# A change to a kernel

A Trainium2 kernel in Tile. Each change is traced through the code before it is run; then its result is given, and at the end why.

## The kernel

This version passes the check below. Lines that stand in the diff are not repeated here, as marked.

~~~python
from contextlib import ExitStack
import concourse.bass as bass
import concourse.tile as tile
from concourse import mybir
from concourse._compat import with_exitstack
from concourse.masks import make_identity
F32 = mybir.dt.float32
BF16 = mybir.dt.bfloat16
FP8 = mybir.dt.float8e4
I32 = mybir.dt.int32
U8 = mybir.dt.uint8
AF = mybir.ActivationFunctionType
ALU = mybir.AluOpType
AX = mybir.AxisListType
PSUM = bass.MemoryType.PSUM
DRAM = bass.MemoryType.DRAM
EPS = 1e-5
MAGIC = 12582912.0
@with_exitstack
def flamingo_gated_layer(
# ... lines 21 to 26 stand in the diff
    g_ffn: bass.AP,
    wqT: bass.AP,
    wkvT: bass.AP,
    w1T: bass.AP,
    b1: bass.AP,
    w2T: bass.AP,
    b2: bass.AP,
    out: bass.AP,
):
    nc = tc.nc
    class Ordered:
        def __init__(self, engine):
            self.engine = engine
        def __getattr__(self, name):
            build = getattr(self.engine, name)
            return lambda *args, **kw: tc.keep_in_program_order(build(*args, **kw))
    pe, dve, act = Ordered(nc.tensor), Ordered(nc.vector), Ordered(nc.scalar)
    gp, sp = Ordered(nc.gpsimd), Ordered(nc.sync)
    P = 128
    B, S, D = x.shape
    CY, M = ctxT.shape[1], ctxT.shape[2]
    F = w1T.shape[1]
    NT = B * S
    NQ = 2
    CP = S // NQ
    H, DH = 16, 32
    HG = P // DH
    NG = H // HG
    NKC = 6
    KC = M // NKC
    MH = M // 2
    NDC, NYC, NFC = D // P, CY // P, F // P
    assert NQ * CP == S and NKC * KC == M and KC <= P and NT % P == 0
    const = ctx.enter_context(tc.tile_pool(name="const", bufs=1))
# ... lines 61 to 66 stand in the diff
    nc.vector.tensor_copy(identb, ident)
    ones = const.tile([P, P], F32, name="ones")
    nc.vector.memset(ones, 1.0)
    gates = const.tile([P, 2], F32, name="gates")
    sp.dma_start(gates[:, 0:1], g_xattn.partition_broadcast(P))
    sp.dma_start(gates[:, 1:2], g_ffn.partition_broadcast(P))
    tg = const.tile([P, 2], F32, name="tg")
    nc.scalar.activation(tg, gates, AF.Tanh)
    mask_u8 = const.tile([CP, B, NQ], U8, name="mask_u8")
    sp.dma_start(mask_u8, maskT)
    qscale = const.tile([CP, B, NQ], F32, name="qscale")
    nc.vector.tensor_copy(qscale, mask_u8)
    nc.vector.tensor_scalar(qscale, qscale, DH ** -0.5, None, ALU.mult)
    w1q = wts.tile([P, NDC, F], FP8, name="w1q")
    w2q = wts.tile([P, NFC, D], FP8, name="w2q")
    wmean = const.tile([P, 2], F32, name="wmean")
    wscale = const.tile([P, 2], F32, name="wscale")
    magic = const.tile([P, 1], F32, name="magic")
    nc.vector.memset(magic, -MAGIC)
# ... lines 86 to 98 stand in the diff
    def pool(name, bufs, space=None):
        kw = {} if space is None else {"space": space}
        return es.enter_context(tc.tile_pool(name=name, bufs=bufs, **kw))
    wp = pool("wqkv", 1)
    yp = pool("y", 2)
# ... lines 104 to 110 stand in the diff
    smp = pool("small", 2)
    HB, XG = 2, 2
    hp = pool("h", HB)
    xgp = pool("xg", XG)
    smf = pool("smallf", 3)
    fp = pool("f", 1)
    ps_s = pool("ps_s", 1, PSUM)
    ps_m = pool("ps_m", 4, PSUM)
    wq_sb = wp.tile([P, NDC, D], F32, name="wq_sb")
    wkv_sb = wp.tile([P, NYC, 2 * D], F32, name="wkv_sb")
    ones3 = wp.tile([P, P], BF16, name="ones3")
    dve.memset(ones3, 1.0)
    nbs = [wp.tile([CP, NQ, HG, DH], BF16, name=f"nb{i}") for i in range(2)]
    for nb in nbs:
        gp.memset(nb, 0.0)
# ... lines 126 to 147 stand in the diff
            for t in range(NQ):
                dve.bn_stats(st[:, t, :], x_of[b][:, t, :])
                dve.bn_aggr(mv[:, t, :], st[:, t, :])
        def scale():
# ... lines 152 to 183 stand in the diff
        def piece(half):
            pk = ps_m.tile([P, 512], F32, tag="m", name=f"pk_{b}_{g}_{half}")
            for c in range(NYC):
                pe.matmul(
                    pk[:, :MH], wkv_sb[:, c, g * P : (g + 1) * P],
                    y_of[b][:, c, half * MH : (half + 1) * MH],
                    start=(c == 0), stop=(c == NYC - 1),
                )
            act.copy(kT[:, half * MH : (half + 1) * MH], pk[:, :MH])
        return [lambda h=h: piece(h) for h in range(2)]
    def v_piece(b, hv, i, only=None):
        if (b, hv) not in v_of:
            v_of[b, hv] = vp.tile([KC, NKC, D // 2], F32, tag="v", name=f"v_{b}_{hv}")
        v = v_of[b, hv]
        cols = slice(D + hv * D // 2, D + (hv + 1) * D // 2)
        pv = ps_m.tile([P, 2, D // 2], F32, tag="m", name=f"pv_{b}_{hv}_{i}_{only}")
        part = slice(0, 2) if only is None else slice(only, only + 1)
        for a in range(2)[part]:
            kc = 2 * i + a
            for c in range(NYC):
                pe.matmul(
                    pv[:KC, a, :], y_of[b][:, c, kc * KC : (kc + 1) * KC], wkv_sb[:, c, cols],
                    start=(c == 0), stop=(c == NYC - 1),
                )
        to = v[:, 2 * i : 2 * i + 2, :]
        if i % 2:
            dve.tensor_copy(to[:, part], pv[:KC, part])
        else:
            act.copy(to[:, part], pv[:KC, part])
    MQ = M // 3
    TAKES = [
        [(0, 0, 2 * MQ, 0)],
        [(0, 2 * MQ, M, 0), (1, 0, MQ, MQ)],
        [(1, MQ, M, 0)],
    ]
    def maxima(b, g, i):
        qT, kT = q_of[b], k_of[b, g]
        if i == 0:
            mx_of[b, g] = smp.tile([CP, HG, 4], F32, tag="mx", name=f"mx_{b}_{g}")
        mx = mx_of[b, g]
        s = ps_s.tile([P, HG, 512], F32, tag="s", name=f"sm_{b}_{g}_{i}")
        for t, lo, hi, col in TAKES[i]:
            for j in range(HG):
                rows = slice(j * DH, (j + 1) * DH)
                pe.matmul(
                    s[:CP, j, col : col + hi - lo],
                    qT[rows, g, t * CP : (t + 1) * CP], kT[rows, lo:hi],
                    start=True, stop=True,
                )
        if i == 1:
            dve.tensor_reduce(
                mx[:, :, 1:3], s[:CP, :, : 2 * MQ].rearrange("p j (a n) -> p j a n", a=2),
                AX.X, ALU.max,
            )
        else:
            at = 3 * (i // 2)
            dve.tensor_reduce(
                mx[:, :, at : at + 1], s[:CP, :, : 2 * MQ].unsqueeze(2), AX.X, ALU.max
            )
    def minus_max(n):
        b, g = steps[n]
        nb = nbs[n % 2]
        w = smp.tile([CP, NQ, HG, 3], F32, tag="nm", name=f"nm_{b}_{g}")
        dve.tensor_reduce(
            w[:, :, :, 0].rearrange("p t j -> p j t"),
            mx_of.pop((b, g)).rearrange("p j (t a) -> p j t a", a=2), AX.X, ALU.max, negate=True,
        )
        for i in range(3):
            with nc.allow_low_precision(reason="the three parts add up to the maximum exactly"):
                dve.tensor_reduce(nb[:, :, :, i], w[:, :, :, : i + 1], AX.X, ALU.add)
            if i < 2:
                dve.tensor_reduce(
                    w[:, :, :, i + 1], nb[:, :, :, i : i + 1], AX.X, ALU.add, negate=True
                )
    def turn_max(n):
        b, g = steps[n]
        pn = ps_m.tile([P, NQ, CP], BF16, tag="m", name=f"pn_{b}_{g}")
        for t in range(NQ):
            pe.transpose(
                pn[:, t, :], nbs[n % 2][:, t].rearrange("p j r -> p (j r)"), identb[:CP, :CP]
            )
        nT = smp.tile([P, S], BF16, tag="nT", name=f"nT_{b}_{g}")
        act.copy(nT, pn.rearrange("p t n -> p (t n)"))
        nT_of[b, g] = nT
    def weights(b, g, u):
        qT, kT, nT = q_of[b], k_of[b, g], nT_of[b, g]
        s = ps_s.tile([P, HG, 512], F32, tag="s", name=f"se_{b}_{g}_{u}")
        for j in range(HG):
            pe.matmul(
                s[:KC, j, : 2 * S].rearrange("p (i n) -> p i n", i=2),
                ones3[j * DH : j * DH + 3, :KC],
                nT[j * DH : j * DH + 3, :].unsqueeze(1).to_broadcast([3, 2, S]),
                start=True, stop=False,
            )
        for i in range(2):
            c = 2 * u + i
            for j in range(HG):
                rows = slice(j * DH, (j + 1) * DH)
                pe.matmul(
                    s[:KC, j, i * S : (i + 1) * S],
                    kT[rows, c * KC : (c + 1) * KC], qT[rows, g, :],
                    start=False, stop=(i == 1),
                )
        p = pp.tile([KC, HG, 2, S], F32, tag="p", name=f"p_{b}_{g}_{u}")
        act.activation(p.rearrange("p j i n -> p j (i n)"), s[:KC, :, : 2 * S], AF.Exp)
        p_of[b, g, u] = p
        if u == 0:
            acc_of[b, g] = accp.tile([KC, HG, S], F32, tag="acc", name=f"acc_{b}_{g}")
        acc = acc_of[b, g]
        if u == 0:
            gp.tensor_tensor(acc, p[:, :, 0, :], p[:, :, 1, :], ALU.add)
        else:
            for i in range(2):
                gp.tensor_tensor(acc, acc, p[:, :, i, :], ALU.add)
    def values(b, g):
        po = ps_m.tile([P, 512], F32, tag="m", name=f"po_{b}_{g}")
        po_of[b, g] = po
        v = v_of[b, g // 2]
        for c in range(NKC):
            for j in range(HG):
                at = ((g % 2) * HG + j) * DH
                pe.matmul(
                    po[j * DH : (j + 1) * DH, :S], v[:, c, at : at + DH],
                    p_of[b, g, c // 2][:, j, c % 2, :],
                    start=(c == 0), stop=(c == NKC - 1),
                )
    def sums(b, g):
        po, acc = po_of[b, g], acc_of.pop((b, g))
        for j in range(HG):
            pe.matmul(
                po[j * DH : (j + 1) * DH, S : 2 * S], ones[:KC, :DH], acc[:, j, :],
                start=True, stop=True,
            )
        oT = smp.tile([P, 2 * S], F32, tag="oT", name=f"oT_{b}_{g}")
        act.copy(oT, po[:, : 2 * S])
        po_of[b, g] = oT
    def finish(b, g):
        oT = po_of.pop((b, g))
        pyt = ps_m.tile([P, 2, NQ, P], F32, tag="m", name=f"pyt_{b}_{g}")
        for a in range(2):
            for t in range(NQ):
                at = a * S + t * CP
                pe.transpose(pyt[:CP, a, t, :], oT[:, at : at + CP], ident)
        rd = smp.tile([CP, NQ, HG], F32, tag="rd", name=f"rd_{b}_{g}")
        dve.reciprocal(
            rd, pyt[:CP, 1].rearrange("p t (j d) -> p t j d", j=HG)[:, :, :, 0]
        )
        yo = smp.tile([CP, NQ, P], F32, tag="yo", name=f"yo_{b}_{g}")
        dve.tensor_tensor(
            yo.rearrange("p t (j d) -> p t j d", j=HG),
            pyt[:CP, 0].rearrange("p t (j d) -> p t j d", j=HG),
            rd.unsqueeze(3).to_broadcast([CP, NQ, HG, DH]),
            ALU.mult,
# ... lines 337 to 346 stand in the diff
        tot = const.tile([P, 2], F32, name="wtot")
        held = {}
        def fetch(which, i, tag):
            wl = hp.tile([P, F // 2], F32, tag="h", name=f"{tag}_{which}_{i}")
            if which == 0:
                c, h = divmod(i, NW // NDC)
                n = F * NDC // NW
                sp.dma_start(wl, w1T[c * P : (c + 1) * P, h * n : (h + 1) * n])
                held[tag, which, i] = wl, w1q[:, c, h * n : (h + 1) * n]
                return
            k = NFC // NW
            sp.dma_start(
                wl.rearrange("p (k d) -> p k d", k=k),
                w2T[i * k * P : (i + 1) * k * P, :].rearrange("(k p) d -> p k d", p=P),
            )
            held[tag, which, i] = wl, w2q[:, i * k : (i + 1) * k, :].rearrange("p k d -> p (k d)")
        def add_up(which, i):
            wl, _ = held.pop(("wa", which, i))
            dve.tensor_reduce(
                parts[:, which, i : i + 1], wl, AX.X, ALU.add, apply_absolute_value=True
            )
        def mean():
            dve.tensor_reduce(tot, parts, AX.X, ALU.add)
            pm = ps_m.tile([P, 512], F32, tag="m", name="pwm")
            pe.matmul(pm[:, 0:2], ones, tot, start=True, stop=True)
            dve.tensor_scalar(wmean, pm[:, 0:2], 1.0 / (D * F), 1e-5, ALU.mult, ALU.max)
            dve.reciprocal(wscale, wmean)
            dve.tensor_scalar(w127, wmean, 1.0 / 127.0, None, ALU.mult)
            dve.tensor_tensor(w127[:, 1:2], w127[:, 1:2], tg[:, 1:2], ALU.mult)
            dve.tensor_scalar(b2g, b2g, tg[:, 1:2], None, ALU.mult)
        def quantise(which, i):
            wl, to = held.pop(("wb", which, i))
            dve.tensor_scalar(wl, wl, wscale[:, which : which + 1], 1.0, ALU.mult, ALU.min)
            dve.tensor_scalar(wl, wl, -1.0, MAGIC, ALU.max, ALU.add)
            dve.tensor_scalar(to, wl, -MAGIC, None, ALU.add, saturate=False)
        every = [(w, i) for w in range(2) for i in range(NW)]
        units = [lambda: fetch(*every[0], "wa")]
        for n, wi in enumerate(every):
            def one(n=n, wi=wi):
                if n + 1 < len(every):
                    fetch(*every[n + 1], "wa")
                add_up(*wi)
            units.append(one)
        def between():
            fetch(*every[0], "wb")
            mean()
        units.append(between)
        for n, wi in enumerate(every):
            def two(n=n, wi=wi):
                if n + 1 < len(every):
                    fetch(*every[n + 1], "wb")
                quantise(*wi)
            units.append(two)
        return units
    NTI = NT // P
    TG = 2
    NF = NTI // TG
    def quant_scales(s, r, amax, n, tag, unit):
# ... lines 405 to 417 stand in the diff
        rows = slice(i * TG * P, (i + 1) * TG * P)
        def a_load():
            s["xg"] = xgp.tile([P, TG, D], F32, tag="xg", name=f"xg_{i}")
            sp.dma_start(s["xg"], x1_d[rows, :].rearrange("(t p) d -> p t d", p=P))
        def a_stats():
            st = smf.tile([P, TG, 6], F32, tag="st2", name=f"st2_{i}")
            s["mv"] = smf.tile([P, TG, 2], F32, tag="mv2", name=f"mv2_{i}")
            for t in range(TG):
                dve.bn_stats(st[:, t, :], s["xg"][:, t, :])
                dve.bn_aggr(s["mv"][:, t, :], st[:, t, :])
        def a_rsqrt():
            ve = smf.tile([P, TG], F32, tag="ve2", name=f"ve2_{i}")
            s["nm"] = smf.tile([P, TG], F32, tag="nm2", name=f"nm2_{i}")
            gp.tensor_scalar(s["nm"], s["mv"][:, :, 0], -1.0, None, ALU.mult)
            gp.tensor_scalar(ve, s["mv"][:, :, 1], 1.0 + EPS, EPS * EPS, ALU.mult, ALU.add)
            s["r"] = rsqrt(smf, ve, TG, P, "r2")
        def a_norm():
            s["xc"] = fp.tile([P, TG, D], F32, tag="xc", name=f"xc_{i}")
            for t in range(TG):
                act.activation(
                    s["xc"][:, t, :], s["xg"][:, t, :], AF.Identity, bias=s["nm"][:, t : t + 1]
                )
        def a_max():
            s["amax"] = smf.tile([P, TG], F32, tag="amax2", name=f"amax2_{i}")
            dve.tensor_reduce(s["amax"], s["xc"], AX.X, ALU.max, apply_absolute_value=True)
        def a_scales(k):
            if k == 0:
                s["sa"] = quant_scales(s, s["r"], s["amax"], TG, "qa", w127[:, 0:1])
            next(s["sa"], None)
        def a_grid():
            for t in range(TG):
                gp.tensor_scalar(
# ... lines 450 to 455 stand in the diff
            s["xq"] = fp.tile([P, TG, D], BF16, tag="xq", name=f"xq_{i}")
            act.activation(s["xq"], s["xc"], AF.Identity, bias=magic)
        def a_turn():
            s["xT"] = fp.tile([P, TG, NDC, P], BF16, tag="xT", name=f"xT_{i}")
            for t in range(TG):
                sp.dma_start_transpose(s["xT"][:, t], s["xq"][:, t, :])
        def b_matmul(t, f):
            if f == 0:
                s["h", t] = hp.tile([P, F], F32, tag="h", name=f"h_{i}_{t}")
                s["ssq", t] = smf.tile([P, 1], F32, tag="ssq", name=f"ssq_{i}_{t}")
                s["hm", t] = smf.tile([P, 2], F32, tag="hm", name=f"hm_{i}_{t}")
            cols = slice(f * 512, (f + 1) * 512)
            ph = ps_m.tile([P, 512], F32, tag="m", name=f"ph_{i}_{t}_{f}")
            for k in range(NDC):
                pe.matmul(
                    ph, s["xT"][:, t, k, :], w1q[:, k, cols],
                    start=(k == 0), stop=(k == NDC - 1),
                )
            dve.scalar_tensor_tensor(
                s["h", t][:, cols], ph, s["qa"][1][:, t : t + 1], b1_sb[:, cols],
                ALU.mult, ALU.add,
            )
        def b_gelu(t):
            h = s["h", t]
# ... lines 480 to 486 stand in the diff
            dve.tensor_reduce(
                s["hm", t][:, half : half + 1], s["h", t][:, cols], AX.X, ALU.max,
                apply_absolute_value=True,
            )
        def c_scales(t, k):
            if k == 0:
                hmax = smf.tile([P, 1], F32, tag="hmax", name=f"hmax_{i}_{t}")
                dve.tensor_reduce(hmax, s["hm", t], AX.X, ALU.max)
                u = smf.tile([P, 1], F32, tag="u3", name=f"u3_{i}_{t}")
                gp.tensor_scalar(u, s["ssq", t], 1.0 / F, EPS, ALU.mult, ALU.add)
                r = rsqrt(smf, u, 1, P, "r3")
                s["sb", t] = quant_scales(s, r, hmax, 1, f"qb{t}", w127[:, 1:2])
            next(s["sb", t], None)
        def c_grid(t):
            h = s["h", t]
            gp.tensor_scalar(h, h, s[f"qb{t}"][0], MAGIC, ALU.mult, ALU.add)
        def c_round(t):
            s["hq", t] = fp.tile([P, F], BF16, tag="hq", name=f"hq_{i}_{t}")
            act.activation(s["hq", t], s.pop(("h", t)), AF.Identity, bias=magic)
        def c_turn(t):
            s["hT", t] = fp.tile([P, NFC, P], BF16, tag="hT", name=f"hT_{i}_{t}")
            sp.dma_start_transpose(s["hT", t], s.pop(("hq", t)))
        def c_matmul(t, half):
            cols = slice(half * D // 2, (half + 1) * D // 2)
            po = ps_m.tile([P, D // 2], F32, tag="m", name=f"po2_{i}_{t}_{half}")
            for k in range(NFC):
                pe.matmul(
                    po, s["hT", t][:, k, :], w2q[:, k, cols], start=(k == 0), stop=(k == NFC - 1)
# ... lines 515 to 523 stand in the diff
            ("rsqrt", 1, "stats", 0, 0, 0, a_rsqrt),
            ("norm", 2, "rsqrt", 0, 1.2, 0, a_norm),
            ("max", 1, "norm", 0, 0, 1.1, a_max),
            ("sa0", 1, "max", 0, 0, 0, lambda: a_scales(0)),
# ... lines 528 to 533 stand in the diff
        parts = [first]
        for t in range(TG):
            part = []
            for f in range(4):
                part.append((
                    f"b{t}{f}", 0 if f else 3, f"b{t}0" if f else "turn", 0.9, 0, 0.75,
                    lambda t=t, f=f: b_matmul(t, f),
                ))
            part.append((f"gelu{t}", 1, f"b{t}3", 0, 1.9, 0, lambda t=t: b_gelu(t)))
            part.append((f"square{t}", 1, f"gelu{t}", 0, 1.9, 0, lambda t=t: b_square(t)))
            for a in range(2):
                part.append((f"hm{t}{a}", 1, f"gelu{t}", 0, 0, 1.2, lambda t=t, a=a: b_max(t, a)))
            part.append((f"sb{t}0", 1, f"square{t}", 0, 0, 0.2, lambda t=t: c_scales(t, 0)))
            part.append((f"sb{t}1", 2, f"sb{t}0", 0, 0, 0.2, lambda t=t: c_scales(t, 1)))
            part.append((f"sb{t}2", 1, f"sb{t}1", 0, 0, 0, lambda t=t: c_scales(t, 2)))
            part.append((f"cgrid{t}", 0, f"sb{t}2", 0, 0, 0, lambda t=t: c_grid(t)))
            part.append((f"cround{t}", 2, f"cgrid{t}", 0, 1.9, 0, lambda t=t: c_round(t)))
            part.append((f"cturn{t}", 0, f"cround{t}", 0, 0, 0, lambda t=t: c_turn(t)))
            for a in range(2):
                part.append((
# ... lines 554 to 575 stand in the diff
            }
            if name[-1].isdigit():
                t = int(name[len(name.rstrip("0123456789"))])
                (p1, t1), (ph, th) = (divmod(pair * TG + t - n, TG) for n in (1, HB))
                before = {
                    f"b{t}0": [(pair, "turn"), (ph, f"cround{th}"), (p1, f"b{t1}3")],
                    f"square{t}": [(p1, f"square{t1}")],
# ... lines 583 to 594 stand in the diff
            while True:
                if self.next < NF and (self.next + 1) * TG * P <= stored * S:
                    if len(self.parts) <= 2 * TG:
                        self.parts += [[self.next, part] for part in ffn_units(self.next)]
                        self.next += 1
                found = next(
                    (
                        (p, u)
                        for p in (self.parts[::-1] if newest else self.parts)
                        for u in p[1]
                        if all(not us or min(us, most) <= room
                               for us, most, room in zip(u[3:6], (0.3, 9.0, 9.0), rooms))
                        and self.ready(p[0], u)
                    ),
                    None,
                )
                if found is None:
                    break
                (pair, units), unit = found
                units.remove(unit)
                self.at[pair, unit[0]] = self.slot
                unit[6]()
                rooms = [room - us for us, room in zip(unit[3:6], rooms)]
                self.parts = [p for p in self.parts if p[1]]
            self.slot += 1
# ... lines 620 to 658 stand in the diff
        last = steps[n - 1] if 0 < n else None
        slots = [[] for _ in range(6)]
        quick = []
        def put(k, us, fn, first=False):
# ... lines 663 to 702 stand in the diff
                    maxima(*nxt, k // 2)
            elif n < N:
                weights(b, g, k // 2)
            if k == 4 and nxt:
                minus_max(n + 1)
            used = sum(us for us, _ in slots[k])
            early = [unit for us, unit in slots[k] if unit in quick]
            for unit in early:
                unit()
            if wunits:
                if k in (1, 3, 5):
                    wunits.pop(0)()
# ... lines 715 to 727 stand in the diff
):
    import numpy as np
    import concourse.bacc as bacc
    from concourse.bass_utils import run_bass_kernel_spmd
    x = np.asarray(x)
    B, S, D = x.shape
# ... lines 734 to 739 stand in the diff
        "g_ffn": np.asarray(g_ffn),
        "wqT": np.asarray(L0_xattn_Wq).T,
        "wkvT": np.asarray(L0_xattn_Wkv).T,
        "w1T": np.asarray(L0_ffn_w1).T,
        "b1": np.asarray(L0_ffn_b1),
        "w2T": np.asarray(L0_ffn_w2).T,
        "b2": np.asarray(L0_ffn_b2),
    }
    nc = bacc.Bacc("TRN2", target_bir_lowering=False, num_devices=1)
    arrays, args = {}, []
    for name, a in ins.items():
        a = np.ascontiguousarray(a)
        arrays[f"in_{name}"] = a
        args.append(
            nc.dram_tensor(f"in_{name}", a.shape, mybir.dt.from_np(a.dtype), kind="ExternalInput").ap()
        )
    args.append(nc.dram_tensor("out", (B * S, D), F32, kind="ExternalOutput").ap())
    with tile.TileContext(nc) as tc:
        flamingo_gated_layer(tc, *args)
    r = run_bass_kernel_spmd(nc, [arrays], core_ids=[0])
    return r.results[0]["out"].reshape(B, S, D)
~~~

## The check

Each version is built for the chip and then run in the instruction-level simulator with its race detector on. The run must end, and the outputs must be finite and agree with the reference within bounds. A version can fail by a data race, a semaphore race, a deadlock, NaN or inf, wrong values, a read of memory that it has not written, or a refusal by the build. The simulator fills memory that was never written with NaN and refuses most reads of bytes that still belong to an earlier tile. Tile gives a tile its slot at its first write; tiles of one tag take their slots in the order in which the code first writes them, while other ready work may be reordered; a deadlock over slots is found when the kernel is built. The race detector takes semaphore waits and drains, with what follows from them, as order. Queue order serves between TensorE's matmuls and transposes, except in the row-tile case below; on another engine it does not order a compute instruction's write after an earlier compute instruction's read, whatever the distance. It also counts as data races, when nothing orders them, two engines on one PSUM bank and 32-partition quadrant, reads included; two matmuls from different row tiles of one tiling mode into one bank and quadrant; and two Pool instructions in which different Q7 cores both read or both write the same 16 partitions, the cores being counted from each operand's start partition. A wait on an engine's compute instruction covers its earlier compute instructions. Most reads of SBUF or PSUM bytes last written under another tensor's name are refused, padding included.

## Change 1, to the kernel above

~~~diff
--- before.py
+++ after.py
@@ -21,6 +21,7 @@
     ctx: ExitStack,
     tc: tile.TileContext,
     x: bass.AP,
+    xT: bass.AP,
     ctxT: bass.AP,
     maskT: bass.AP,
     g_xattn: bass.AP,
@@ -61,6 +62,7 @@
     wts = ctx.enter_context(tc.tile_pool(name="wts", bufs=1))
     dram = ctx.enter_context(tc.tile_pool(name="dram", bufs=1, space=DRAM))
     x1_d = dram.tile([NT, D], F32, name="x1_d")
+    r_d = dram.tile([B, S], F32, name="r_d")
     ident = const.tile([P, P], F32, name="ident")
     make_identity(nc, ident)
     identb = const.tile([P, P], BF16, name="identb")
@@ -86,13 +88,19 @@
     def rsqrt(pool, v, n, p, tag):
         y = pool.tile([P, n], F32, tag=f"{tag}_y", name=f"{tag}_y")[:p]
         a = pool.tile([P, n], F32, tag=f"{tag}_a", name=f"{tag}_a")[:p]
+        m = pool.tile([P, n], F32, tag=f"{tag}_m", name=f"{tag}_m")[:p]
         gp.tensor_scalar(
             y.bitcast(I32), v.bitcast(I32), -0.5, float(0x5F3759DF), ALU.mult, ALU.add
         )
+        gp.tensor_scalar(m, v, -0.5, None, ALU.mult)
         for _ in range(3):
+            if n == 1:
+                gp.tensor_scalar(a, y, y, m, ALU.mult, ALU.mult)
+                gp.tensor_scalar(y, a, 1.5, y, ALU.add, ALU.mult)
+                continue
             gp.tensor_tensor(a, y, y, ALU.mult)
-            gp.tensor_tensor(a, a, v, ALU.mult)
-            gp.tensor_scalar(a, a, -0.5, 1.5, ALU.mult, ALU.add)
+            gp.tensor_tensor(a, a, m, ALU.mult)
+            gp.tensor_scalar(a, a, 1.5, None, ALU.add)
             gp.tensor_tensor(y, y, a, ALU.mult)
         return y
     es = ctx.enter_context(ExitStack())
@@ -104,7 +112,7 @@
     vp = pool("v", 3)
     kp = pool("k", 3)
     xp = pool("x", 3)
-    np_ = pool("xn", 1)
+    xtp = pool("xT", 1)
     qp = pool("q", 2)
     pp = pool("p", 4)
     accp = pool("acc", 2)
@@ -126,22 +134,39 @@
     b1_sb = wp.tile([P, F], F32, name="b1_sb")
     b2g = wp.tile([P, D], F32, name="b2g")
     w127 = wp.tile([P, 2], F32, name="w127")
-    x_of, y_of, q_of, k_of, v_of = {}, {}, {}, {}, {}
+    x_of, y_of, xT_of, q_of, k_of, v_of = {}, {}, {}, {}, {}, {}
     mx_of, nT_of, p_of, acc_of, po_of = {}, {}, {}, {}, {}
     steps = [(b, g) for b in range(B) for g in range(NG)]
     N = len(steps)
-    def load_y(b):
+    def load_y(b, pieces=1):
         y_of[b] = yp.tile([P, NYC, M], F32, tag="y", name=f"y_{b}")
-        sp.dma_start(y_of[b], ctxT[b].rearrange("(c p) m -> p c m", p=P))
+        for i in range(pieces):
+            keys = slice(i * M // pieces, (i + 1) * M // pieces)
+            sp.dma_start(
+                y_of[b][:, :, keys], ctxT[b].rearrange("(c p) m -> p c m", p=P)[:, :, keys]
+            )
     def load_x(b):
         x_of[b] = xp.tile([CP, NQ, D], F32, tag="x", name=f"x_{b}")
         sp.dma_start(x_of[b], x[b].rearrange("(t p) d -> p t d", p=CP))
+    def load_xT(b):
+        xT_of[b] = xtp.tile([P, NDC, S], F32, tag="xT", name=f"xTb_{b}")
+        sp.dma_start(xT_of[b], xT[b].rearrange("(c p) s -> p c s", p=P))
+    def centre(lo, hi):
+        pw = ps_m.tile([P, 512], F32, tag="m", name=f"pwq_{lo}")
+        for c in range(NDC):
+            pe.matmul(
+                pw[:, : hi - lo], ones, wq_sb[:, c, lo:hi], start=(c == 0), stop=(c == NDC - 1)
+            )
+        for c in range(NDC):
+            dve.scalar_tensor_tensor(
+                wq_sb[:, c, lo:hi], pw[:, : hi - lo], -1.0 / D, wq_sb[:, c, lo:hi],
+                ALU.mult, ALU.add,
+            )
     def q_units(b):
         st = smp.tile([CP, NQ, 6], F32, tag="st", name=f"st_{b}")
         mv = smp.tile([CP, NQ, 2], F32, tag="mv", name=f"mv_{b}")
         ve = smp.tile([CP, NQ], F32, tag="ve", name=f"ve_{b}")
-        xn = np_.tile([CP, NQ, D], F32, tag="xn", name=f"xn_{b}")
-        xnT = np_.tile([P, NDC, S], F32, tag="xnT", name=f"xnT_{b}")
+        rb = smp.tile([P, S], F32, tag="rb", name=f"rb_{b}")
         qT = qp.tile([P, NG, S], F32, tag="qT", name=f"qT_{b}")
         q_of[b] = qT
         def stats():
@@ -152,32 +177,28 @@
             gp.tensor_scalar(ve, mv[:, :, 1], EPS, None, ALU.add)
             r = rsqrt(smp, ve, NQ, CP, "r1")
             gp.tensor_tensor(ve, r, qscale[:, b, :], ALU.mult)
-        def apply():
-            for t in range(NQ):
-                dve.tensor_scalar(
-                    xn[:, t, :], x_of[b][:, t, :], mv[:, t, 0:1], ve[:, t : t + 1],
-                    ALU.subtract, ALU.mult,
-                )
-        def turn(c2):
-            pt = ps_m.tile([P, 2, NQ, CP], F32, tag="m", name=f"pxn_{b}_{c2}")
-            for i in range(2):
-                c = 2 * c2 + i
+        def spread():
+            if b == 0:
+                pr = ps_m.tile([P, NQ, CP], F32, tag="m", name="prb")
                 for t in range(NQ):
-                    pe.transpose(
-                        pt[:, i, t, :], xn[:, t, c * P : (c + 1) * P], ident[:CP, :CP]
+                    pe.matmul(
+                        pr[:, t, :], ve[:, t : t + 1].to_broadcast([CP, P]), ident[:CP, :CP],
+                        start=True, stop=True,
                     )
-            act.copy(xnT[:, 2 * c2 : 2 * c2 + 2, :], pt.rearrange("p c t n -> p c (t n)"))
+                act.copy(rb, pr.rearrange("p t n -> p (t n)"))
+                return
+            with nc.allow_non_contiguous_dma(reason="one number of each token"):
+                sp.dma_start(r_d[b].rearrange("(t p) -> p t", p=CP), ve)
+            sp.dma_start(rb, r_d[b].partition_broadcast(P))
         def q_piece(g):
             pq = ps_m.tile([P, 512], F32, tag="m", name=f"pq_{b}_{g}")
             for c in range(NDC):
                 pe.matmul(
-                    pq[:, :S], wq_sb[:, c, g * P : (g + 1) * P], xnT[:, c, :],
+                    pq[:, :S], wq_sb[:, c, g * P : (g + 1) * P], xT_of[b][:, c, :],
                     start=(c == 0), stop=(c == NDC - 1),
                 )
-            act.copy(qT[:, g, :], pq[:, :S])
-        return [stats, scale, apply], [lambda i=i: turn(i) for i in range(2)], [
-            lambda g=g: q_piece(g) for g in range(NG)
-        ]
+            dve.tensor_tensor(qT[:, g, :], pq[:, :S], rb, ALU.mult)
+        return [stats, scale, spread], [lambda g=g: q_piece(g) for g in range(NG)]
     def k_units(b, g):
         kT = kp.tile([P, M], F32, tag="kT", name=f"kT_{b}_{g}")
         k_of[b, g] = kT
@@ -337,10 +358,10 @@
         )
         cols = slice(g * P, (g + 1) * P)
         gp.tensor_tensor(x_of[b][:, :, cols], x_of[b][:, :, cols], yo, ALU.add)
-        if g == NG - 1:
-            sp.dma_start(
-                x1_d[b * S : (b + 1) * S, :].rearrange("(t p) d -> p t d", p=CP), x_of[b]
-            )
+    def store(b):
+        sp.dma_start(
+            x1_d[b * S : (b + 1) * S, :].rearrange("(t p) d -> p t d", p=CP), x_of[b]
+        )
     def weight_units():
         NW = 8
         parts = const.tile([P, 2, NW], F32, name="wparts")
@@ -405,13 +426,19 @@
         a = smf.tile([P, n], F32, tag=f"{tag}_am", name=f"{tag}_am")
         c = smf.tile([P, n], F32, tag=f"{tag}_c", name=f"{tag}_c")
         s[tag] = c, a
-        gp.tensor_tensor(a, r, amax, ALU.mult)
-        gp.tensor_scalar(a, a, 1e-5, None, ALU.max)
+        if n == 1:
+            gp.tensor_scalar(a, amax, r, 1e-5, ALU.mult, ALU.max)
+        else:
+            gp.tensor_tensor(a, r, amax, ALU.mult)
+            gp.tensor_scalar(a, a, 1e-5, None, ALU.max)
         yield
         dve.reciprocal(c, a)
         yield
-        gp.tensor_scalar(c, c, 127.0, None, ALU.mult)
-        gp.tensor_tensor(c, c, r, ALU.mult)
+        if n == 1:
+            gp.tensor_scalar(c, c, 127.0, r, ALU.mult, ALU.mult)
+        else:
+            gp.tensor_scalar(c, c, 127.0, None, ALU.mult)
+            gp.tensor_tensor(c, c, r, ALU.mult)
         gp.tensor_scalar(a, a, unit, None, ALU.mult)
     def ffn_units(i):
         s = {}
@@ -450,6 +477,7 @@
                     s["xc"][:, t, :], s["xc"][:, t, :], s["qa"][0][:, t : t + 1], MAGIC,
                     ALU.mult, ALU.add,
                 )
+        def a_bias():
             for t in range(TG):
                 gp.tensor_tensor(s["xg"][:, t, :], s["xg"][:, t, :], b2g, ALU.add)
         def a_round():
@@ -480,7 +508,7 @@
             act.activation(h, h, AF.Gelu)
         def b_square(t):
             h = s["h", t]
-            junk = fp.tile([P, F], BF16, tag="xc", name=f"junk_{i}_{t}")
+            junk = fp.tile([P, F], BF16, tag="junk", name=f"junk_{i}_{t}")
             act.activation(junk, h, AF.Square, accum_out=s["ssq", t])
         def b_max(t, half):
             cols = slice(half * F // 2, (half + 1) * F // 2)
@@ -515,9 +543,9 @@
                 )
             o = s["xg"][:, t, cols]
             dve.scalar_tensor_tensor(o, po, s[f"qb{t}"][1], o, ALU.mult, ALU.add)
-            if half:
-                at = (i * TG + t) * P
-                sp.dma_start(out[at : at + P, :], s["xg"][:, t, :])
+        def c_store(t):
+            at = (i * TG + t) * P
+            sp.dma_start(out[at : at + P, :], s["xg"][:, t, :])
         first = [
             ("load", 0, None, 0, 0, 0, a_load),
             ("stats", 4, "load", 0, 0, 1.6, a_stats),
@@ -528,6 +556,7 @@
             ("sa1", 1, "sa0", 0, 0, 0.2, lambda: a_scales(1)),
             ("sa2", 1, "sa1", 0, 0, 0, lambda: a_scales(2)),
             ("grid", 0, "sa2", 0, 0, 0, a_grid),
+            ("bias", 1, "grid", 0, 0, 0, a_bias),
             ("round", 2, "grid", 0, 1.1, 0, a_round),
             ("turn", 0, "round", 0, 0, 0, a_turn),
         ]
@@ -554,22 +583,28 @@
                     f"c{t}{a}", 0 if a else 3, f"c{t}0" if a else f"cturn{t}",
                     1.8, 0, 0.4, lambda t=t, a=a: c_matmul(t, a),
                 ))
+            part.append((f"out{t}", 1, f"c{t}1", 0, 0, 0, lambda t=t: c_store(t)))
             parts.append(part)
         return parts
+    TAKES_US = {
+        "load": [("SP", 4.0)], "stats": [("DVE", 1.7)], "rsqrt": [("POOL", 3.6)],
+        "norm": [("ACT", 1.4)], "max": [("DVE", 1.2)], "sa0": [("POOL", 0.5)],
+        "sa1": [("DVE", 0.2)], "sa2": [("POOL", 0.6)], "grid": [("POOL", 1.4)],
+        "bias": [("POOL", 2.5)], "round": [("ACT", 1.2)], "turn": [("SP", 2.7)],
+        "b": [("PE", 0.9), ("DVE", 0.75)], "gelu": [("ACT", 1.9)], "square": [("ACT", 2.1)],
+        "hm": [("DVE", 1.2)], "sb0": [("DVE", 0.2), ("POOL", 3.7)], "sb1": [("DVE", 0.2)],
+        "sb2": [("POOL", 0.6)], "cgrid": [("POOL", 2.0)], "cround": [("ACT", 2.0)],
+        "cturn": [("SP", 2.3)], "c": [("PE", 1.75), ("DVE", 0.5)], "out": [("SP", 2.0)],
+    }
     class Ffn:
         def __init__(self):
             self.slot = 0
             self.parts = []
             self.next = 0
             self.at = {}
-        def ready(self, pair, unit):
-            name, lag, after = unit[:3]
-            if after is not None:
-                at = self.at.get((pair, after))
-                if at is None or self.slot < at + lag:
-                    return False
+        def behind(self, pair, name):
             before = {
-                "load": [(pair - XG, f"c{TG - 1}1")],
+                "load": [(pair - XG, f"out{TG - 1}")],
                 "norm": [(pair - 1, "round")],
                 "round": [(pair - 1, "turn")],
                 "turn": [(pair - 1, f"b{TG - 1}3")],
@@ -583,12 +618,16 @@
                     f"sb{t}0": [(pair, f"hm{t}0"), (pair, f"hm{t}1"), (p1, f"sb{t1}2")],
                     f"cround{t}": [(p1, f"cturn{t1}")],
                     f"cturn{t}": [(p1, f"c{t1}1")],
+                    f"c{t}0": [(pair, "bias")],
                 }
-            if name.startswith("square") and any(
-                n == "norm" and (p, "round") not in self.at for p, n in self.at
-            ):
-                return False
-            return all(p < 0 or (p, n) in self.at for p, n in before.get(name, []))
+            return [at for at in before.get(name, []) if at[0] >= 0]
+        def ready(self, pair, unit):
+            name, lag, after = unit[:3]
+            if after is not None:
+                at = self.at.get((pair, after))
+                if at is None or self.slot < at + lag:
+                    return False
+            return all(at in self.at for at in self.behind(pair, name))
         def fill(self, rooms, stored, newest=False):
             rooms = list(rooms)
             rooms[0] += self.late(stored)
@@ -620,39 +659,74 @@
         def late(self, stored):
             ready = stored * S // P - TG * self.next + sum(p[1][-1][0][0] == "c" for p in self.parts)
             return 0.3 * max(0, ready - (LATE if stored < B - 3 else 1))
-        def done(self):
-            return self.next == NF and not self.parts
+        def drain(self):
+            free = dict.fromkeys(("PE", "ACT", "DVE", "POOL", "SP"), 0.0)
+            end = {}
+            def takes(name):
+                kind = name.rstrip("0123456789")
+                return TAKES_US.get(kind + name[-1]) or TAKES_US[kind]
+            while self.next < NF:
+                self.parts += [[self.next, part] for part in ffn_units(self.next)]
+                self.next += 1
+            while self.parts:
+                self.slot += 10
+                found = []
+                for part in self.parts:
+                    pair, units = part
+                    for n, unit in enumerate(units):
+                        if self.ready(pair, unit):
+                            name, _, after = unit[:3]
+                            first = [(pair, after)] + self.behind(pair, name)
+                            at = max(end.get(x, 0.0) for x in first)
+                            left = sum(us for u in units[n:] for _, us in takes(u[0]))
+                            left += 20.0 * (units[-1][0] == "turn")
+                            found.append((max(at, free[takes(name)[0][0]]), -left, part, unit))
+                at, _, part, unit = min(found, key=lambda f: f[:2])
+                part[1].remove(unit)
+                self.at[part[0], unit[0]] = self.slot
+                unit[6]()
+                for engine, us in takes(unit[0]):
+                    at = max(at, free[engine])
+                    free[engine] = at + (0.1 if engine == "SP" else us)
+                    at += us
+                end[part[0], unit[0]] = at
+                self.parts = [p for p in self.parts if p[1]]
+            return end
     w_kv = wkvT.rearrange("(c p) e -> p c e", p=P)
+    w_q = wqT.rearrange("(c p) e -> p c e", p=P)
     load_x(0)
-    load_y(0)
-    sp.dma_start(wkv_sb[:, :, :D], w_kv[:, :, :D])
-    sp.dma_start(wq_sb, wqT.rearrange("(c p) e -> p c e", p=P))
+    sp.dma_start(wkv_sb[:, :, :P], w_kv[:, :, :P])
+    load_y(0, 2)
+    sp.dma_start(wq_sb[:, :, :P], w_q[:, :, :P])
+    load_xT(0)
+    sp.dma_start(wkv_sb[:, :, P:D], w_kv[:, :, P:D])
+    sp.dma_start(wq_sb[:, :, P:], w_q[:, :, P:])
     sp.dma_start(wkv_sb[:, :, D:], w_kv[:, :, D:])
     load_y(1)
     load_x(1)
     sp.dma_start(b1_sb, b1.partition_broadcast(P))
     sp.dma_start(b2g, b2.partition_broadcast(P))
-    norm, turns, qs = q_units(0)
+    norm, q0 = q_units(0)
     ks = k_units(0, 0) + k_units(0, 1)
-    for unit in norm + ks[:2] + turns + qs[:1]:
+    for unit in norm[:2] + ks[:2] + norm[2:]:
         unit()
+    centre(0, P)
+    q0[0]()
     maxima(0, 0, 0)
-    dve.tensor_scalar(wkv_sb[:, :, D:], wkv_sb[:, :, D:], tg[:, 0:1], None, ALU.mult)
-    qs[1]()
     ks[2]()
     maxima(0, 0, 1)
     ks[3]()
-    qs[2]()
+    centre(P, D)
+    q0[1]()
     maxima(0, 0, 2)
     minus_max(0)
-    qs[3]()
-    for i in range(3):
-        v_piece(0, 0, i)
-    v_piece(0, 1, 0)
+    dve.tensor_scalar(wkv_sb[:, :, D:], wkv_sb[:, :, D:], tg[:, 0:1], None, ALU.mult)
     ffn = Ffn()
     wunits = weight_units()
     LATE = 3
     PE_ROOM = 2.7, 2.2
+    v_left = [(b, hv, i) for b in range(B) for hv in range(2) for i in range(NKC // 2)]
+    V_MORE = {0: 2, 2: 1, 3: 1, 4: 1}
     for n in range(N + 1):
         b, g = steps[n] if n < N else (B, 0)
         nxt = steps[n + 1] if n + 1 < N else None
@@ -663,40 +737,43 @@
             slots[k].append((us, fn))
             if first:
                 quick.append(fn)
+        def put_values(*ks):
+            if v_left:
+                at = v_left.pop(0)
+                for i, k in enumerate(ks):
+                    put(k, 2.7 / len(ks), lambda i=i: v_piece(*at, i if len(ks) > 1 else None))
         if n < N:
             put(0, 0.2, lambda: turn_max(n), first=True)
         if last:
-            put(1, 2.3, lambda: values(*last), first=True)
-            put(3, 0.5, lambda: sums(*last), first=True)
+            put(2, 2.7, lambda: (values(*last), sums(*last)), first=True)
             put(4, 0.5, lambda: finish(*last), first=True)
+            if last[1] == NG - 1:
+                put(5, 0.0, lambda: store(last[0]), first=True)
         if n + 2 < N:
             ks = k_units(*steps[n + 2])
             put(0, 1.9, ks[0])
-            put(2, 1.9, ks[1])
+            put(1, 1.9, ks[1])
         if n < N and g == 2 and b + 2 < B:
             put(0, 0.0, lambda: (load_y(b + 2), load_x(b + 2)))
+        if n in V_MORE:
+            put_values(V_MORE[n])
+        if n < 2:
+            put(4, 1.5, q0[n + 2])
+        if n < N and g < 2:
+            put_values(3, 4)
+        if n < N:
+            put_values(5)
         more = b + 1 < B and n < N
         if more and g == 0:
-            norm, turns, qs = q_units(b + 1)
+            norm, qs = q_units(b + 1)
             put(0, 0.0, norm[0], first=True)
             put(2, 0.0, norm[1], first=True)
             put(4, 0.0, norm[2], first=True)
-            put(5, 2.7, lambda: v_piece(b + 1, 0, 0))
-        if n < N and g < 2:
-            put(3, 1.4, lambda: v_piece(b, 1, g + 1, 0))
-            put(4, 1.4, lambda: v_piece(b, 1, g + 1, 1))
         if more and g == 1:
-            put(0, 0.25, turns[0])
-            put(2, 0.25, turns[1])
-            put(5, 2.7, lambda: v_piece(b + 1, 0, 1))
-        if more and g == 2:
-            put(3, 1.5, qs[0])
-            put(4, 1.5, qs[1])
-            put(5, 2.7, lambda: v_piece(b + 1, 0, 2))
-        if more and g == 3:
-            put(3, 1.5, qs[2])
-            put(4, 1.5, qs[3])
-            put(5, 2.7, lambda: v_piece(b + 1, 1, 0))
+            put(5, 0.0, lambda: load_xT(b + 1))
+        if more and g > 1:
+            put(3, 1.5, qs[2 * g - 4])
+            put(4, 1.5, qs[2 * g - 3])
         for k in range(6):
             if k % 2 == 0:
                 if nxt:
@@ -715,13 +792,12 @@
             else:
                 ffn.fill(
                     (PE_ROOM[k % 2] - used, (1.1, 2.2)[k % 2], 1.7),
-                    B if n == N and k > 4 else (n - 1) // NG if n else 0,
+                    (n - (k < 5)) // NG if n else 0,
                 )
             for us, unit in slots[k]:
                 if unit not in quick:
                     unit()
-    while not ffn.done():
-        ffn.fill((1.9, 9.0, 9.0), B, newest=True)
+    ffn.drain()
 def kernel(
     x, ctx_768, mask_BxS_bk0, g_xattn, g_ffn, L0_xattn_Wq, L0_xattn_Wkv,
     L0_ffn_w1, L0_ffn_b1, L0_ffn_w2, L0_ffn_b2,
@@ -734,6 +810,7 @@
     mask = np.asarray(mask_BxS_bk0).reshape(B, 2, S // 2)
     ins = {
         "x": x,
+        "xT": x.transpose(0, 2, 1),
         "ctxT": np.asarray(ctx_768).transpose(0, 2, 1),
         "maskT": mask.transpose(2, 0, 1),
         "g_xattn": np.asarray(g_xattn),
~~~

### Trace

1. Hunks in order.
 - New operand `xT`, and new DRAM tile `r_d` [B, S].
 - `rsqrt` gains tag `_m` and a one-column path with pointer scalars.
 - Pool `xn` (bufs 1) becomes `xT` (bufs 1); `load_y` can split; `load_xT` and `centre` are new.
 - `q_units` loses `xn`/`xnT` and gains `rb` (pool `small`, bufs 2), `spread`, and a DVE evacuation into `qT`.
 - The x1 store becomes `store(b)`; `quant_scales` gets a one-column path.
 - `a_bias` leaves `a_grid`; `junk` gets its own tag; `c_store` becomes the unit `out{t}`.
 - `behind`, `TAKES_US` and `drain` are new.
 - The prologue is reordered, V pieces come from `v_left`, `values` and `sums` share slot 2, and `xT` goes into the host inputs.

2. Is the algebra of `centre` right? `pw` = `ones`ᵀ·`wq_sb` summed over the four chunks (D = H·DH = 512, NDC = 4), so every partition holds the column sum. `wq_sb + pw·(-1/D)` subtracts the column mean, and Wcᵀx equals Wᵀ(x − mean). The per-token factor `ve` (rstd × `qscale`) is then applied by `dve.tensor_tensor(qT[:, g, :], pq[:, :S], rb, ALU.mult)`. All chunks are read by PE before DVE's in-place write, under one tensor name, so the dependency is tracked. Widths 128 and 384 fit a bank, and each DVE instruction has only one PSUM input. The values hold.

3. `spread` for b = 0: the stationary operand is `ve[:, t:t+1]` with step 0 over 128 columns, the moving one is `ident[:CP, :CP]`. Output [p, n] = ve[n, t], as `rb` needs. Does the second `start=True` in the same bank hurt? It clears bits and not data, as the Trainium skill's PSUM page states, and nothing accumulates here. The t = 0 result survives, and `act.copy` reads it afterwards.

4. `spread` for b ≥ 1: `sp.dma_start(r_d[b]..., ve)`, then `sp.dma_start(rb, r_d[b].partition_broadcast(P))`. The Trainium skill's DMA page says two DMAs on one queue are not ordered, so a completion wait is needed between them. `r_d` comes from a tile pool, as `x1_d` does, and Tile emits waits from access history. All S numbers of row b are written before the read, since (t p) covers NQ·CP = S. Each b has its own row, so no write follows a read of the same bytes.

5. `rb` has two slots. rb_0 is read by `q0[2]` at n=0 k=4 and `q0[3]` at n=1 k=4; rb_1 is written at n=0 k=4 in the other slot; rb_2 at n=4, after rb_0's last reader. The single `xT` slot: xT_0's last reader is `q0[3]` at n=1 k=4, and `load_xT(1)` comes at n=1 k=5. Later, q pieces 0..3 of b+1 run at g=2 and g=3 (2g−4 gives 0 and 2), and the next load is at the following g=1. The order closes.

6. Are the q pieces ready for `maxima`? Piece 1 is in the prologue, piece 2 at n=0 (read at n=1), piece 3 at n=1 (read at n=2). For b=1, piece 0 at n=2 precedes `maxima(1,0,*)` at n=3. Good.

7. V pieces by hand.
 - n=0: (0,0,0) at k=2, (0,0,1) halves at k=3 and 4, (0,0,2) at k=5. `values(0,0)` is at n=1 k=2.
 - n=1: (0,1,0), (0,1,1).
 - n=2: (0,1,2) at k=1, (1,0,0). `values(0,2)` at n=3 is served.
 - n=3: (1,0,1), (1,0,2).
 - n=4: (1,1,0), (1,1,1), (1,1,2).
 - n=5: (2,0,0), (2,0,1); n=6 and 7 one each; n=8 two, so v(2,1) is complete before n=11.
 
 Slots (3): v(1,1) first written at n=4 takes v(0,0), last read at n=2. v(2,0) at n=5 k=3 takes v(0,1), last read at n=4 k=2. v(2,1) at n=7 takes v(1,0), last read at n=6.

8. One place is suspicious: `load_y(2)` stands at n=2 k=0, but (0,1,2) reads y_0 at n=2 k=1. With two `y` slots the load must wait for that PE read, which is issued later. Does PE in turn need something behind this load on SP? At n=2 k=1 the weight unit's `add_up` uses a fetch made at n=1 k=5, already ahead of the load. The K unit there reads y_1, and the transpose needs `nbs` from DVE. None needs a later SP instruction, so SP stalls briefly and then proceeds. For b=1 the V work ends at n=4, before n=6.

9. `p` slots (4): the last step holds 3, `weights` u=0 at k=1 takes the fourth, and u=1 at k=3 needs `values`, run early at k=2. `values` ends before `sums` starts in the same bank, so the `first_mm` clears cost no partial sum. `po` is then copied by ACT.

10. Store order: `store(b)` is a quick unit at k=5 of n=4b+4, before `fill` there, and `(n - (k < 5)) // NG` reaches b+1 only at that k. `a_load` therefore always follows the store it reads. At n=N the store of B−1 precedes `drain`.

11. Could `load(pair)` pass `out0` of pair−2 and wedge SP? It waits on `out1` only. In `fill`, `out0` costs nothing and its part precedes t=1. In `drain`, c01's end is no later than c11's, and a tie goes to the earlier part, so `out0` precedes `out1`. Closed by `min(found, key=lambda f: f[:2])`.

12. The other single slots: `xc` waits for `round`, `xq` for `turn`, `xT` for `b13`, `hq` for `cturn`, `hT` for `c1`; `h`, with two slots, waits for `cround` two back. `junk` is no longer shared with `xc`, which is why the old `square` test can go. `bias` must precede `c{t}0`, by `(pair, "bias")`. `TAKES_US` resolves all printed names ("sb00" to "sb0", "b03" to "b"). `late` no longer counts parts, as their last name begins with "o"; that alters only pacing.

13. Pool: `(y*y)*m`, then `(a+1.5)*y`, is the old Newton step; both pointer scalars are fp32 [P, 1], and one dtype is what the Vector page asks of two. All operands start at partition 0, so each Q7 core keeps its own 16 partitions. `gp.tensor_scalar(c, c, 127.0, r, ...)` matches the two old lines.

14. Space: `xn` gives back NQ·D·4 = 4096 bytes, `junk` takes F·2 = 4096 (F = 2048), and `xnT` equals `xT`. Growth is two `rb` of 4·S bytes, at most 2048 as 2S ≤ 512, plus small `_m` tiles. S and M are not printed, so no total can be formed.

15. Weighing: no step reaches a failure. The riskiest new access is the y_0 read after `load_y(2)`, closed because nothing PE needs there lies behind that load on SP. Next comes the DRAM round trip through `r_d`, closed by the tracked tile. What is left is unseen space and the step-0 stationary operand. The forecast is a pass.

Verdict before the run: it passes the check (chance of passing: 77 in 100).

### Result

The version passed the check.

## Why change 1 passed

A near version was refused by the build:

~~~text
ValueError: I-186: Engine Pool is invalid for TensorScalarPtr instruction. Must be DVE. A scalar_tensor_tensor runs only on the Vector engine (DVE), and the compiler refuses the program. Use nc.vector.scalar_tensor_tensor
  line 700, in flamingo_gated_layer: unit()
  line 173, in scale: r = rsqrt(smp, ve, NQ, CP, "r1")
  line 99, in rsqrt: gp.scalar_tensor_tensor(y, a, 1.5, y, ALU.add, ALU.mult)
  line 43, in <lambda>: return lambda *args, **kw: tc.keep_in_program_order(build(*args, **kw))
~~~

From that version to this one:

~~~diff
--- before.py
+++ after.py
@@ -95,7 +95,12 @@
         gp.tensor_scalar(m, v, -0.5, None, ALU.mult)
         for _ in range(3):
+            if n == 1:
+                gp.tensor_scalar(a, y, y, m, ALU.mult, ALU.mult)
+                gp.tensor_scalar(y, a, 1.5, y, ALU.add, ALU.mult)
+                continue
             gp.tensor_tensor(a, y, y, ALU.mult)
             gp.tensor_tensor(a, a, m, ALU.mult)
-            gp.scalar_tensor_tensor(y, a, 1.5, y, ALU.add, ALU.mult)
+            gp.tensor_scalar(a, a, 1.5, None, ALU.add)
+            gp.tensor_tensor(y, y, a, ALU.mult)
         return y
     es = ctx.enter_context(ExitStack())
@@ -422,10 +427,17 @@
         c = smf.tile([P, n], F32, tag=f"{tag}_c", name=f"{tag}_c")
         s[tag] = c, a
-        gp.tensor_tensor(a, r, amax, ALU.mult)
-        gp.tensor_scalar(a, a, 1e-5, None, ALU.max)
+        if n == 1:
+            gp.tensor_scalar(a, amax, r, 1e-5, ALU.mult, ALU.max)
+        else:
+            gp.tensor_tensor(a, r, amax, ALU.mult)
+            gp.tensor_scalar(a, a, 1e-5, None, ALU.max)
         yield
         dve.reciprocal(c, a)
         yield
-        gp.scalar_tensor_tensor(c, c, 127.0, r, ALU.mult, ALU.mult)
+        if n == 1:
+            gp.tensor_scalar(c, c, 127.0, r, ALU.mult, ALU.mult)
+        else:
+            gp.tensor_scalar(c, c, 127.0, None, ALU.mult)
+            gp.tensor_tensor(c, c, r, ALU.mult)
         gp.tensor_scalar(a, a, unit, None, ALU.mult)
     def ffn_units(i):
@@ -755,8 +767,9 @@
         if more and g == 0:
             norm, qs = q_units(b + 1)
-            put(0, 0.0, lambda: load_xT(b + 1))
             put(0, 0.0, norm[0], first=True)
             put(2, 0.0, norm[1], first=True)
             put(4, 0.0, norm[2], first=True)
+        if more and g == 1:
+            put(5, 0.0, lambda: load_xT(b + 1))
         if more and g > 1:
             put(3, 1.5, qs[2 * g - 4])
~~~

The likeliest break was engine legality in the shortened Pool chains. In `rsqrt` and `quant_scales` one Pool instruction replaces two, and the obvious fusion takes a second tensor.

The near version wrote `gp.scalar_tensor_tensor(y, a, 1.5, y, ALU.add, ALU.mult)`. Its build stopped there with I-186, reached from `scale` through `rsqrt(smp, ve, NQ, CP, "r1")`. The deciding rule comes from the message: a `scalar_tensor_tensor` runs only on DVE.

The version here keeps to `gp.tensor_scalar` and `gp.tensor_tensor`. With `n == 1`, `y`, `m` and `r` hold one number per partition, so they fit as pointer scalars: `gp.tensor_scalar(y, a, 1.5, y, ALU.add, ALU.mult)`. With two columns, as for "r1" with NQ = 2, one number per partition is not enough, and the add and the multiply stay separate. The kernel before the change already gave Pool a pointer scalar in `gp.tensor_scalar(h, h, s[f"qb{t}"][0], MAGIC, ALU.mult, ALU.add)`.

The near version's `gp.scalar_tensor_tensor(c, c, 127.0, r, ALU.mult, ALU.mult)` falls under the same rule, but the build stopped earlier; that line was not run. The last hunk also moves `load_xT(b + 1)` from g = 0 to g = 1, behind the last read of xT_0 that step 5 names; the build stopped before that line too, so no run shows what the old place would have done. The arithmetic is unchanged: a = m·y², then y·(a + 1.5), with m = −v/2.

On a chip. No chip run of this version is shown, and a pass in the simulator leaves that open.

The trace in hindsight. The forecast was right. Step 13 covered the Pool lines that the message's rule concerns: it checked the Newton algebra, the start partitions and the dtype of the two pointer scalars. It did not ask whether Pool accepts the instruction, and took the dtype rule from VectorE; the pass settles that this build accepts it. The pass also settles the space left open in step 14, and the step-0 stationary operand of `spread`.

To carry over. When two Pool instructions are fused into one, check that the fused form exists on Pool: a second operand with one number per partition can be a pointer scalar of `tensor_scalar`, whereas `scalar_tensor_tensor` is refused there.
